# A change to a kernel

A Trainium2 kernel in Tile for eight cores. Each change is traced through the code before it is run; then its result is given, and at the end why.

## The inputs

From the reference program:

~~~python
kernel_name = 'mk_decoder_postln_d1_seqx_r4_e9d6dc'
~~~

The reference program's inputs, by name, type and shape, before any split over the cores:

~~~text
x: bfloat16 [8, 112, 256]
ctx_1024: bfloat16 [8, 375, 256]
L0_attn_qkv_w: bfloat16 [768, 256]
L0_attn_qkv_b: bfloat16 [768]
L0_attn_proj_w: bfloat16 [256, 256]
L0_attn_proj_b: bfloat16 [256]
L0_xattn_ln_gamma: bfloat16 [256]
L0_xattn_ln_beta: bfloat16 [256]
L0_xattn_w_q: bfloat16 [256, 1024]
L0_xattn_w_kv: bfloat16 [256, 2048]
L0_xattn_w_out: bfloat16 [1024, 256]
L0_xattn_b_out: bfloat16 [256]
L0_xattn_gate: bfloat16 [1]
L0_ffn_gate_w: bfloat16 [256, 8]
L0_ffn_ew1: bfloat16 [8, 256, 512]
L0_ffn_ew2: bfloat16 [8, 256, 512]
L0_ffn_ew3: bfloat16 [8, 512, 256]
L0_ffn_sw1: bfloat16 [256, 512]
L0_ffn_sw2: bfloat16 [256, 512]
L0_ffn_sw3: bfloat16 [512, 256]
~~~

## The kernel

This version passes the check below.

~~~python
import math
import numpy as np
import ml_dtypes
import concourse.bass as bass
import concourse.tile as tile
from concourse import mybir
BF = mybir.dt.bfloat16
F32 = mybir.dt.float32
F32R = mybir.dt.float32r
I32 = mybir.dt.int32
ACT = mybir.ActivationFunctionType
ALU = mybir.AluOpType
AX = mybir.AxisListType
ET = mybir.EngineType
EPS = 1e-5
LNEXP = "natural_log_exp_and_others"
SILU = "silu_and_others"
N = 112
HD = 16
KB = 125
P_CAP = 2.0**120
L_SCALE = 2.0**-64
RL_MAX = 35.0
RL_MIN = -80.0
O_MAX = 2.0**96
R_LIM = 1e30
def input_shard_spec():
    return {"ctx_1024": (("core_a", "core_b", "hbm"), None, None)}
def _consts():
    ident = np.eye(128, dtype=np.float32)
    perm = np.zeros((128, 160), np.float32)
    for t in range(2):
        for h in range(2):
            for d in range(16):
                r = h * 16 + d
                perm[t * 32 + r, t * 64 + r] = 1.0
                if d < 8:
                    perm[t * 32 + r + 8, t * 64 + 32 + r] = -1.0
                else:
                    perm[t * 32 + r - 8, t * 64 + 32 + r] = 1.0
    for i in range(32):
        perm[64 + i, 128 + i] = 1.0
    iota = np.tile(np.arange(8, dtype=np.float32)[None, :], (128, 1))
    inv = 1.0 / 10000.0 ** (np.arange(0, HD, 2, dtype=np.float32) / HD)
    fr = np.arange(N, dtype=np.float32)[:, None] * inv[None, :]
    emb = np.concatenate([fr, fr], axis=-1)
    cos = np.tile(np.cos(emb).T, (8, 1))
    sin = np.tile(np.sin(emb).T, (8, 1))
    m0 = ((np.arange(128) % 32) < 16).astype(np.float32)[:, None]
    cb = np.concatenate([ident, perm, iota], axis=1).astype(ml_dtypes.bfloat16)
    cf = np.concatenate([cos, sin, m0, 1.0 - m0], axis=1).astype(np.float32)
    return cb, cf
def kernel(tc, ins, outs):
    nc = tc.nc
    out = outs[0]
    cb_np, cf_np = _consts()
    cb_d = nc.inline_tensor(cb_np, name="cbf")
    cf_d = nc.inline_tensor(cf_np, name="cff")
    V, A, T, G = nc.vector, nc.scalar, nc.tensor, nc.gpsimd
    from contextlib import ExitStack
    with ExitStack() as es:
        P = es.enter_context(tc.tile_pool(name="main", bufs=1))
        PS = es.enter_context(tc.tile_pool(name="ps", bufs=1, space=bass.MemoryType.PSUM))
        def bank(i, shape, dt=F32):
            return PS.tile(shape, dt, tag=f"b{i}", bufs=1, name=f"bk{i}")
        def sb(shape, dt, nm, **kw):
            return P.tile(shape, dt, name=nm, **kw)
        x, ctx = ins["x"], ins["ctx_1024"]
        es.enter_context(
            tc.manual_schedule(engines={ET.PE, ET.Activation, ET.DVE, ET.Pool, ET.SP})
        )
        wz = sb([128, 512], BF, "wz")
        V.memset(wz[:], 0.0)
        ones = sb([128, 128], BF, "ones")
        V.memset(ones[:], 1.0)
        epsc = sb([128, 2], F32, "epsc")
        V.memset(epsc[:, 0:1], EPS)
        V.memset(epsc[:, 1:2], EPS * EPS / (1.0 + EPS))
        cb = sb([128, 296], BF, "cb")
        cf = sb([128, 226], F32, "cf")
        xs = sb([128, 7, 256], BF, "xs")
        xf = x.rearrange("b n d -> (b n) d").rearrange("(t p) d -> p t d", p=128)
        nc.sync.dma_start(out=xs[:, 0:4, :], in_=xf[:, 0:4, :])
        A.dma_start(out=cb[:], in_=cb_d[:, :])
        pid_s = nc.sync.partition_id()
        wqkv = sb([96, 256], BF, "wqkv")
        bqkv = sb([96, 1], BF, "bqkv")
        wv = ins["L0_attn_qkv_w"].rearrange("(s r) d -> s r d", s=3)
        bv = ins["L0_attn_qkv_b"].rearrange("(s r o) -> s r o", s=3, o=1)
        nc.sync.dma_start(out=wqkv[:], in_=wv[:, bass.ds(pid_s * 32, 32), :])
        A.dma_start(out=xs[:, 4:7, :], in_=xf[:, 4:7, :])
        nc.sync.dma_start(out=bqkv[:], in_=bv[:, bass.ds(pid_s * 32, 32), :])
        A.dma_start(out=cf[:], in_=cf_d[:, :])
        cx = sb([KB, 3, 256], BF, "cx")
        A.dma_start(out=cx[:], in_=ctx[0].rearrange("(p k) d -> p k d", k=3))
        wkv = sb([128, 2, 2048], BF, "wkv")
        wkv_r = ins["L0_xattn_w_kv"].rearrange("(k p) m -> p k m", p=128)
        nc.sync.dma_start(out=wkv[:, :, 0:1024], in_=wkv_r[:, :, 0:1024])
        nc.sync.dma_start(out=wkv[:, :, 1024:2048], in_=wkv_r[:, :, 1024:2048])
        wp = sb([128, 2, 256], BF, "wp")
        G.dma_start(out=wp[:], in_=ins["L0_attn_proj_w"].rearrange("(k p) m -> p k m", p=128))
        pb = sb([N, 256], BF, "pb")
        G.dma_start(out=pb[:], in_=ins["L0_attn_proj_b"].rearrange("(o d) -> o d", o=1).to_broadcast([N, 256]))
        gb = sb([128, 2, 2], BF, "gb")
        G.dma_start(out=gb[:, 0, :], in_=ins["L0_xattn_ln_gamma"].rearrange("(k p) -> p k", p=128))
        G.dma_start(out=gb[:, 1, :], in_=ins["L0_xattn_ln_beta"].rearrange("(k p) -> p k", p=128))
        xc = sb([N, 256], BF, "xc")
        nc.sync.dma_start(out=xc[:], in_=x[bass.ds(pid_s, 1), :, :].rearrange("o n d -> (o n) d"))
        wq = sb([128, 2, 1024], BF, "wq")
        nc.sync.dma_start(out=wq[:], in_=ins["L0_xattn_w_q"].rearrange("(k p) m -> p k m", p=128))
        wo = sb([128, 8, 256], BF, "wo")
        wo_r = ins["L0_xattn_w_out"].rearrange("(q t r d) m -> t r d q m", t=2, r=2, d=64)
        for t in range(2):
            for r in range(2):
                nc.sync.dma_start(out=wo[t * 64 : (t + 1) * 64].rearrange("d (q r) m -> r d q m", r=2)[r], in_=wo_r[t, r])
        w1 = sb([128, 9, 2, 512], BF, "w1")
        w2 = sb([128, 9, 2, 512], BF, "w2")
        w3 = sb([128, 9, 4, 256], BF, "w3")
        nc.sync.dma_start(out=w1[:, 8], in_=ins["L0_ffn_sw1"].rearrange("(k p) m -> p k m", p=128))
        nc.sync.dma_start(out=w2[:, 8], in_=ins["L0_ffn_sw2"].rearrange("(k p) m -> p k m", p=128))
        nc.sync.dma_start(out=w3[:, 8], in_=ins["L0_ffn_sw3"].rearrange("(k p) m -> p k m", p=128))
        for e0 in range(0, 8, 2):
            for (w, nm) in ((w1, "L0_ffn_ew1"), (w2, "L0_ffn_ew2"), (w3, "L0_ffn_ew3")):
                nc.sync.dma_start(
                    out=w[:, e0 : e0 + 2],
                    in_=ins[nm][e0 : e0 + 2].rearrange("e (k p) m -> p e k m", p=128),
                )
        ident = cb[:, 0:128]
        perm = cb[0:96, 128:288]
        cosT = cf[:, 0:112]
        sinT = cf[:, 112:224]
        A.preload_act_table_set(LNEXP)
        vx = sb([KB, 3, 16, 65], BF, "vx")
        wpp = sb([128, 2, 16, 32], BF, "wpp")
        vv = sb([N, 8, 2, 32], BF, "vv")
        for q in range(2):
            G.tensor_copy(wpp[:, :, :, q * 16 : q * 16 + 16], wp[:].rearrange("p k (j d) -> p k j d", d=16))
        gt = sb([N, 1], BF, "gt")
        G.dma_start(out=gt[:], in_=ins["L0_xattn_gate"].rearrange("(o d) -> o d", o=1).to_broadcast([N, 1]))
        bo = sb([N, 256], BF, "bo")
        G.dma_start(out=bo[:], in_=ins["L0_xattn_b_out"].rearrange("(o d) -> o d", o=1).to_broadcast([N, 256]))
        gw = sb([128, 2, 8], BF, "gw")
        G.dma_start(out=gw[:], in_=ins["L0_ffn_gate_w"].rearrange("(k p) m -> p k m", p=128))
        G.memset(vx[:, :, :, 64:65], 1.0)
        xpb = sb([N, 256], F32, "xpb")
        G.tensor_tensor(xpb[:], xc[:], pb[:], op=ALU.add)
        gwr = sb([128, 2, 8], F32R, "gwr")
        G.tensor_copy(gwr[:], gw[:])
        identf = sb([N, N], F32, "identf")
        G.tensor_copy(identf[:], ident[0:N, 0:N])
        iota8 = sb([N, 8], F32, "iota8")
        G.tensor_copy(iota8[:], cb[0:N, 288:296])
        gbf = sb([128, 2, 2], F32, "gbf")
        G.tensor_scalar(gbf[:, 0, :], gb[:, 0, :], (1.0 + EPS) ** -0.5, None, op0=ALU.mult)
        G.tensor_copy(gbf[:, 1, :], gb[:, 1, :])
        bad = sb([128, 2], BF, "bad")
        G.memset(bad[:], 0.0)
        dps = bank(5, [128, 512])
        def fill(n, c=512, p=None):
            d = dps if p is None else p
            for _ in range(n):
                T.matmul(d[:, d.shape[1] - c :], lhsT=wz[:, 0 : d.shape[0]], rhs=wz[:, 0:c], start=True, stop=True)
        fill(6)
        xT = sb([128, 2, 896], BF, "xT")
        for u in range(4):
            nt = 2 if u < 3 else 1
            pt = bank(u, [128, 2, 2, 128], BF)
            for j in range(nt):
                for k in range(2):
                    T.transpose(pt[:, k, j, :], xs[:, 2 * u + j, k * 128 : (k + 1) * 128], ident)
            o = xT[:, :, u * 256 : u * 256 + nt * 128].rearrange("p k (j t) -> p k j t", j=nt)
            if u % 2 == 0:
                V.tensor_copy(o, pt[:, :, 0:nt, :])
            else:
                A.copy(o, pt[:, :, 0:nt, :])
        wT = sb([128, 2, 160], BF, "wT")
        pw = bank(4, [128, 2, 160])
        for k in range(2):
            T.matmul(pw[:, k, :], lhsT=wqkv[:, k * 128 : (k + 1) * 128], rhs=perm, start=True, stop=True)
        A.copy(wT[:], pw[:])
        bq = sb([128, 4], F32, "bq")
        pbq = bank(5, [128, 4])
        for g in range(4):
            for t in range(4):
                T.matmul(pbq[g * 32 : (g + 1) * 32, t : t + 1], lhsT=perm[:, t * 32 : (t + 1) * 32], rhs=bqkv[:], start=True, stop=True)
        A.copy(bq[:], pbq[:])
        wpT = sb([128, 4, 256], F32R, "wpT")
        pw4 = bank(6, [128, 4, 256], BF)
        for a in range(4):
            for k in range(2):
                T.transpose(pw4[:, a, k * 128 : (k + 1) * 128], wpp[:, k, 4 * a : 4 * a + 4, :].rearrange("p j d -> p (j d)"), ident)
        V.tensor_scalar(wpT[:, 0:2], pw4[:, 0:2], L_SCALE, None, op0=ALU.mult)
        def qk_proj(bk, col):
            p = bank(bk, [128, 224])
            for k in range(2):
                for g in range(4):
                    T.matmul(
                        p[g * 32 : (g + 1) * 32, :],
                        lhsT=wT[:, k, col : col + 32],
                        rhs=xT[:, k, g * 224 : (g + 1) * 224],
                        start=(k == 0),
                        stop=(k == 1),
                    )
            return p
        def b2(ap):
            return ap.rearrange("p (b n) -> p b n", b=2)
        def rope(pa, pb_, t, r):
            ta = sb([128, 224], F32, f"ta{t}")
            V.scalar_tensor_tensor(b2(ta[:]), b2(pa[:]), bq[:, 2 * t : 2 * t + 1], cosT[:, None, :].to_broadcast([128, 2, 112]), op0=ALU.add, op1=ALU.mult)
            tb = sb([128, 224], F32, f"tb{t}")
            V.scalar_tensor_tensor(b2(tb[:]), b2(pb_[:]), bq[:, 2 * t + 1 : 2 * t + 2], sinT[:, None, :].to_broadcast([128, 2, 112]), op0=ALU.add, op1=ALU.mult)
            V.tensor_tensor(r[:], ta[:], tb[:], op=ALU.add)
        qa_ = qk_proj(7, 0)
        qb_ = qk_proj(0, 32)
        q0 = sb([128, 224], F32, "q0")
        rope(qa_, qb_, 0, q0)
        ka_ = qk_proj(1, 64)
        kb_ = qk_proj(2, 96)
        cT = sb([128, 2, 3, KB], BF, "cT")
        pc = bank(5, [128, 2, 3, 128], BF)
        for b in range(3):
            for k in range(2):
                T.transpose(pc[:, k, b, 0:KB], cx[:, b, k * 128 : (k + 1) * 128], ident[0:KB, 0:KB])
        A.copy(cT[:], pc[:, :, :, 0:KB])
        A.activation(wpT[:, 2:4], pw4[:, 2:4], ACT.Copy, scale=L_SCALE)
        kr = sb([128, 224], F32R, "kr")
        rope(ka_, kb_, 1, kr)
        qm = sb([128, 2, 224], F32R, "qm")
        A.activation(qm[:, 1, :], q0[:], ACT.Copy, scale=cf[:, 225:226])
        V.tensor_scalar(qm[:, 0, :], q0[:], cf[:, 224:225], None, op0=ALU.mult)
        pv = bank(3, [N, 8, 32])
        T.matmul(pv[:], lhsT=bqkv[:].to_broadcast([96, N]), rhs=perm[:, None, 128:160].to_broadcast([96, 8, 32]), start=True, stop=False)
        for b in range(8):
            for k in range(2):
                T.matmul(pv[:, b, :], lhsT=xT[:, k, b * N : (b + 1) * N], rhs=wT[:, k, 128:160], start=False, stop=(k == 1 and b == 7))
        pvr = pv[:].rearrange("p b (h d) -> p b h d", h=2)
        A.copy(vv[:, :, :, 0:16], pvr)
        V.tensor_tensor(vv[:, :, :, 16:32], pvr, vv[:, :, :, 0:16], op=ALU.subtract)
        kT = sb([128, 8, 375], BF, "kT")
        ring2 = [0]
        def nxt():
            ring2[0] += 1
            return 4 + ring2[0] % 2
        def kprep(m, eng):
            pk = bank(nxt(), [128, 375])
            for k in range(2):
                T.matmul(pk[:], lhsT=wkv[:, k, m * 128 : (m + 1) * 128], rhs=cT[:, k].rearrange("p b t -> p (b t)"), start=(k == 0), stop=(k == 1))
            if eng is A:
                A.copy(kT[:, m, :], pk[:])
            else:
                eng.tensor_copy(kT[:, m, :], pk[:])
        def vprep(b, hf, eng):
            pvx = bank(nxt(), [KB, 512])
            for k in range(2):
                T.matmul(pvx[:], lhsT=cT[:, k, b, :], rhs=wkv[:, k, 1024 + hf * 512 : 1536 + hf * 512], start=(k == 0), stop=(k == 1))
            o = vx[:, b, hf * 8 : hf * 8 + 8, 0:64]
            i_ = pvx[:].rearrange("p (h d) -> p h d", h=8)
            if eng is A:
                A.copy(o, i_)
            else:
                eng.tensor_copy(o, i_)
        eg = sb([N, 1], F32, "eg")
        tg = sb([N, 1], F32, "tg")
        def gate_prep():
            A.activation(eg[:], gt[:], ACT.Exp, scale=2.0)
            eg1 = sb([N, 1], F32, "eg1")
            V.tensor_scalar(eg1[:], eg[:], 1.0, None, op0=ALU.add)
            eg2 = sb([N, 1], F32, "eg2")
            V.reciprocal(eg2[:], eg1[:])
            V.tensor_scalar(tg[:], eg2[:], -2.0, 1.0, op0=ALU.mult, op1=ALU.add)
        flag, tiles = {}, {}
        def chain(safe):
            sfx = "s" if safe else ""
            def t_(shape, dt, nm, **kw):
                if nm not in tiles or kw:
                    tiles[nm] = sb(shape, dt, nm + sfx, **kw)
                return tiles[nm]
            def diag(nm, p):
                dg = t_([N, 4, N], BF, p)
                V.tensor_tensor(dg[:], ident[0:N, None, 0:N].to_broadcast([N, 4, N]), nm[:, :, None].to_broadcast([N, 4, N]), op=ALU.mult)
                return dg
            def stats(r, nm):
                st = t_([N, 6], F32, f"st{nm}")
                V.bn_stats(st[:], r[:])
                ag = t_([N, 2], F32, f"ag{nm}")
                V.bn_aggr(ag[:], st[:])
                return ag
            def rstd_of(ag, eps, nm):
                rs = t_([N, 1], F32, f"rs{nm}")
                ln = t_([N, 1], F32, f"ln{nm}")
                A.activation(ln[:], ag[:, 1:2], ACT.Ln, bias=epsc[0:N, 0:1] if eps == EPS else epsc[0:N, 1:2])
                A.activation(rs[:], ln[:], ACT.Exp, scale=-0.5)
                return rs
            if safe:
                A.preload_act_table_set(LNEXP)
            pT = t_([N, 2, 8, 112], BF, "pT")
            sbank = [7, 0, 6, 1]
            def smatmul(st, g, start):
                for b in range(2):
                    T.matmul(st[:, :, b, :], lhsT=kr[g * 32 : (g + 1) * 32, b * N : (b + 1) * N], rhs=qm[g * 32 : (g + 1) * 32, :, b * N : (b + 1) * N], start=start, stop=(start or b == 1))
            po = None
            rl = t_([128, 2, 224], F32, "rl")
            rc = t_([128, 2, 224], F32, "rc")
            oT = t_([128, 4, 112], F32R, "oT")
            def pvhalf(f):
                for c in range(4):
                    rhs = pT[:, :, 4 * f : 4 * f + 4, :].rearrange("p h b (i a c) -> p c a h (b i)", a=4, c=4)
                    for a in range(4):
                        T.matmul(sm[c * 32 : (c + 1) * 32, a, :, 4 * f : 4 * f + 4, :].rearrange("p h b i -> p h (b i)"), lhsT=ones[0:N, 0:32], rhs=rhs[:, c, a], start=True, stop=True)
                for b in range(4 * f, 4 * f + 4):
                    for h in range(2):
                        pg = pT[:, h, b, :].rearrange("p (i a c) -> p c a i", a=4, c=4)
                        for c in range(4):
                            T.matmul(po[c * 32 : (c + 1) * 32, :, h, b, :], lhsT=vv[:, b, h, :], rhs=pg[:, c], start=True, stop=True)
            def lnhalf(f):
                smv = sm[:, :, :, 4 * f : 4 * f + 4, :].rearrange("p a h b i -> p a h (b i)")
                rlv = rl[:, f].rearrange("p (a h r) -> p a h r", a=4, h=2)
                A.activation(rlv, smv, ACT.Ln, scale=L_SCALE)
                A.activation(rc[:, f], rl[:, f], ACT.Exp, scale=-1.0)
            def ohalf(f):
                oTv = oT[:].rearrange("p a (h b i) -> p a h b i", h=2, b=8)[:, :, :, 4 * f : 4 * f + 4, :].rearrange("p a h b i -> p a h (b i)")
                pov = po[:, :, :, 4 * f : 4 * f + 4, :].rearrange("p a h b i -> p a h (b i)")
                V.tensor_tensor(oTv, pov, rc[:, f].rearrange("p (a h r) -> p a h r", a=4, h=2), op=ALU.mult)
            def expo(g, st):
                pg = pT[:, :, 2 * g : 2 * g + 2, :]
                A.activation(pg, st[:], ACT.Exp, scale=0.25)
                if not safe:
                    V.tensor_scalar(pg, pg, P_CAP, None, op0=ALU.min)
            if safe:
                for g in range(4):
                    s = bank(4 + g % 2, [N, 2, 2, 112])
                    for h in range(2):
                        for b in range(2):
                            T.matmul(s[:, h, b, :], lhsT=qm[g * 32 : (g + 1) * 32, h, b * N : (b + 1) * N], rhs=kr[g * 32 : (g + 1) * 32, b * N : (b + 1) * N], start=True, stop=True)
                    nm = t_([N, 4], BF, f"nma{g}")
                    V.tensor_reduce(nm[:], s[:].rearrange("p h b k -> p (h b) k"), axis=AX.X, op=ALU.max, negate=True)
                    dg = diag(nm, f"dga{g}")
                    st = bank(sbank[g], [N, 2, 2, 112])
                    T.matmul(st[:].rearrange("p h b n -> p (h b n)"), lhsT=ones[0:N, 0:N], rhs=dg[:].rearrange("p j n -> p (j n)"), start=True, stop=False)
                    smatmul(st, g, False)
                    expo(g, st)
                po = bank(2, [128, 4, 2, 8, 7])
                sm = bank(3, [128, 4, 2, 8, 7])
                for f in range(2):
                    pvhalf(f)
                    lnhalf(f)
                    ohalf(f)
            else:
                sts = [bank(sbank[g], [N, 2, 2, 112]) for g in range(4)]
                for b in range(2):
                    for g in range(4):
                        T.matmul(sts[g][:, :, b, :], lhsT=kr[g * 32 : (g + 1) * 32, b * N : (b + 1) * N], rhs=qm[g * 32 : (g + 1) * 32, :, b * N : (b + 1) * N], start=True, stop=True)
                kprep(1, A)
                po = bank(2, [128, 4, 2, 8, 7])
                sm = bank(3, [128, 4, 2, 8, 7])
                expo(0, sts[0])
                expo(1, sts[1])
                kprep(2, V)
                pvhalf(0)
                expo(2, sts[2])
                expo(3, sts[3])
                kprep(3, V)
                lnhalf(0)
                pvhalf(1)
                lnhalf(1)
                ohalf(0)
                ohalf(1)
                kprep(4, A)
                kprep(5, A)
            pp = bank(7, [N, 256])
            for a in range(4):
                T.matmul(pp[:], lhsT=oT[:, a, :], rhs=wpT[:, a, :], start=(a == 0), stop=(a == 3))
            if not safe:
                kprep(6, V)
                vprep(0, 0, A)
                vprep(1, 0, A)
            r1 = t_([N, 256], F32, "r1")
            V.tensor_tensor(r1[:], pp[:], xpb[:], op=ALU.add)
            ag1 = stats(r1, "1")
            rsn = rstd_of(ag1, EPS * EPS / (1.0 + EPS), "n")
            if not safe:
                vprep(2, 0, A)
            xn = t_([N, 256], BF, "xn")
            V.tensor_scalar(xn[:], r1[:], ag1[:, 0:1], rsn[:], op0=ALU.subtract, op1=ALU.mult)
            pxn = bank(6, [128, 2, 128], BF)
            xnT = t_([128, 2, N], BF, "xnT")
            for k in range(2):
                T.transpose(pxn[:, k, 0:N], xn[:, k * 128 : (k + 1) * 128], ident[0:N, 0:N])
                V.tensor_scalar(xnT[:, k, :], pxn[:, k, 0:N], gbf[:, 0, k : k + 1], gbf[:, 1, k : k + 1], op0=ALU.mult, op1=ALU.add)
            qT = t_([128, 8, N], BF, "qT")
            for hf in range(2):
                pq = bank(7 - 4 * hf, [128, 4, N])
                for m in range(4):
                    for k in range(2):
                        T.matmul(pq[:, m, :], lhsT=wq[:, k, (hf * 4 + m) * 128 : (hf * 4 + m + 1) * 128], rhs=xnT[:, k, :], start=(k == 0), stop=(k == 1))
                if hf == 0:
                    A.copy(qT[:, 0:4, :], pq[:])
                else:
                    V.tensor_copy(qT[:, 4:8, :], pq[:])
            rs1 = rstd_of(ag1, EPS, "1")
            if not safe:
                gate_prep()
                kprep(7, V)
                vprep(0, 1, V)
                vprep(1, 1, V)
                vprep(2, 1, V)
            x1 = t_([N, 256], F32, "x1")
            V.tensor_scalar(x1[:], r1[:], ag1[:, 0:1], rs1[:], op0=ALU.subtract, op1=ALU.mult)
            xb1 = t_([N, 256], F32, "xb1")
            V.scalar_tensor_tensor(xb1[:], bo[:], tg[:], x1[:], op0=ALU.mult, op1=ALU.add)
            pout = bank(6, [N, 256])
            rv = t_([N, 16, 1], F32, "rv")
            px = t_([KB, 4, 3, 4, N], BF, "px")
            ring = [0]
            sring = [0, 1, 2, 3]
            dgs = {}
            def smax(G_):
                hf, par = G_ // 2, G_ % 2
                r0 = par * 64
                nm = t_([N, 4], BF, f"nmx{G_}")
                for j in range(4):
                    s = bank(j, [N, 375])
                    T.matmul(s[:], lhsT=qT[r0 : r0 + 64, 4 * hf + j, :], rhs=kT[r0 : r0 + 64, 4 * hf + j, :], start=True, stop=True)
                    V.tensor_reduce(nm[:, j : j + 1], s[:], axis=AX.X, op=ALU.max, negate=True)
                dgs[G_] = diag(nm, f"dgx{G_}")
            def xst(hf, b):
                sts = []
                for par in range(2):
                    st = bank(ring[0] % 4, [KB, 4, N])
                    ring[0] += 1
                    sts.append(st)
                    if safe:
                        T.matmul(st[:], lhsT=ones[0:N, 0:KB], rhs=dgs[2 * hf + par][:], start=True, stop=False)
                for j in range(4):
                    for par in range(2):
                        r0 = par * 64
                        T.matmul(
                            sts[par][:, j, :],
                            lhsT=kT[r0 : r0 + 64, 4 * hf + j, b * KB : (b + 1) * KB],
                            rhs=qT[r0 : r0 + 64, 4 * hf + j, :],
                            start=not safe,
                            stop=(not safe or j == 3),
                        )
                for par in range(2):
                    A.activation(px[:, 2 * hf + par, b], sts[par][:], ACT.Exp, scale=0.125)
            pvos = {}
            def xpv(G_, blks):
                hf, par = G_ // 2, G_ % 2
                if G_ not in pvos:
                    pvos[G_] = bank(4 + G_ % 2, [N, 4, 65])
                pvo = pvos[G_]
                for b in blks:
                    for j in range(4):
                        T.matmul(pvo[:, j, :], lhsT=px[:, G_, b, j, :], rhs=vx[:, b, hf * 8 + 2 * j + par, :], start=(b == 0 and j == 0), stop=(b == 2 and j == 3))
                if 2 not in blks:
                    return
                V.reciprocal(rv[:, 4 * G_ : 4 * G_ + 4, :], pvo[:, :, 64:65])
                ob = t_([N, 4, 64], BF, f"ob{G_}")
                V.tensor_tensor(ob[:], pvo[:, :, 0:64], rv[:, 4 * G_ : 4 * G_ + 4, :].to_broadcast([N, 4, 64]), op=ALU.mult)
                return ob
            def xwo(G_, ob):
                hf, par = G_ // 2, G_ % 2
                pot = bank(7, [128, 2, 128], BF)
                for k in range(2):
                    T.transpose(pot[:, k, 0:N], ob[:, 2 * k : 2 * k + 2, :].rearrange("p j d -> p (j d)"), ident[0:N, 0:N])
                ot = t_([128, 2, N], BF, f"ot{G_}")
                V.tensor_copy(ot[:], pot[:, :, 0:N])
                for k in range(2):
                    T.matmul(pout[:], lhsT=ot[:, k, :], rhs=wo[:, (2 * hf + k) * 2 + par, :], start=(G_ == 0 and k == 0), stop=(G_ == 3 and k == 1))
            if safe:
                for G_ in range(4):
                    smax(G_)
            xst(0, 0)
            xst(0, 1)
            xst(0, 2)
            xpv(0, (0, 1))
            xpv(1, (0, 1))
            xst(1, 0)
            ob0 = xpv(0, (2,))
            ob1 = xpv(1, (2,))
            xst(1, 1)
            xwo(0, ob0)
            xst(1, 2)
            xwo(1, ob1)
            xpv(2, (0, 1))
            xpv(3, (0, 1))
            ob2 = xpv(2, (2,))
            ob3 = xpv(3, (2,))
            xwo(2, ob2)
            xwo(3, ob3)
            r2 = t_([N, 256], F32, "r2")
            V.scalar_tensor_tensor(r2[:], pout[:], tg[:], xb1[:], op0=ALU.mult, op1=ALU.add)
            ag2 = stats(r2, "2")
            rs2 = rstd_of(ag2, EPS, "2")
            A.preload_act_table_set(SILU)
            x2 = t_([N, 256], F32, "x2")
            V.tensor_scalar(x2[:], r2[:], ag2[:, 0:1], rs2[:], op0=ALU.subtract, op1=ALU.mult)
            px2 = bank(7, [128, 2, N])
            x2T = t_([128, 2, N], BF, "x2T")
            x2R = t_([128, 2, N], F32R, "x2R")
            for k in range(2):
                T.transpose(px2[:, k, :], x2[:, k * 128 : (k + 1) * 128], identf[:])
            V.tensor_copy(x2T[:], px2[:])
            A.copy(x2R[:], px2[:])
            we = t_([N, 8], F32, "we")
            def gate_mm():
                plg = bank(7, [N, 8])
                for k in range(2):
                    T.matmul(plg[:], lhsT=x2R[:, k, :], rhs=gwr[:, k, :], start=(k == 0), stop=(k == 1))
                return plg
            def gating(plg):
                lg = t_([N, 8], F32, "lg")
                V.tensor_copy(lg[:], plg[:])
                m8 = t_([N, 8], F32, "m8")
                V.max(m8[:], lg[:])
                i8 = t_([N, 8], mybir.dt.uint32, "i8")
                V.max_index(i8[:], m8[:], lg[:])
                i8f = t_([N, 8], F32, "i8f")
                V.tensor_copy(i8f[:], i8[:])
                dd = t_([N, 1], F32, "dd")
                V.tensor_tensor(dd[:], m8[:, 0:1], m8[:, 1:2], op=ALU.subtract)
                th = t_([N, 1], F32, "th")
                A.activation(th[:], dd[:], ACT.Tanh, scale=0.5)
                p12 = t_([N, 2], F32, "p12")
                V.tensor_scalar(p12[:, 0:1], th[:], 0.5, 0.5, op0=ALU.mult, op1=ALU.add)
                V.tensor_scalar(p12[:, 1:2], th[:], -0.5, 0.5, op0=ALU.mult, op1=ALU.add)
                wa = t_([N, 8], F32, "wa")
                V.tensor_scalar(wa[:], iota8[:], i8f[:, 0:1], p12[:, 0:1], op0=ALU.is_equal, op1=ALU.mult)
                wb = t_([N, 8], F32, "wb")
                V.tensor_scalar(wb[:], iota8[:], i8f[:, 1:2], p12[:, 1:2], op0=ALU.is_equal, op1=ALU.mult)
                V.tensor_tensor(we[:], wa[:], wb[:], op=ALU.add)
            order = [8] + list(range(8))
            if safe:
                tiles.pop("sg")
                tiles.pop("hh")
                tiles.pop("accn")
            hhs = {}
            acc = [x2]
            def up(i):
                e = order[i]
                h1 = bank(i % 3, [128, 4, N])
                h2 = bank(3 + i % 3, [128, 4, N])
                for (h_, w_) in ((h1, w1), (h2, w2)):
                    for m in range(4):
                        for k in range(2):
                            T.matmul(h_[:, m, :], lhsT=w_[:, e, k, m * 128 : (m + 1) * 128], rhs=x2T[:, k, :], start=(k == 0), stop=(k == 1))
                sg = t_([128, 4, N], BF, "sg", bufs=3)
                A.activation(sg[:], h1[:], ACT.Silu)
                hh = t_([128, 4, N], BF, "hh", bufs=3)
                V.tensor_tensor(hh[:], h2[:], sg[:], op=ALU.mult)
                hhs[i] = hh
            def down(i):
                e = order[i]
                pe = bank(6 + i % 2, [N, 256])
                for k in range(4):
                    T.matmul(pe[:], lhsT=hhs[i][:, k, :], rhs=w3[:, e, k, :], start=(k == 0), stop=(k == 3))
                na = t_([N, 256], F32, "accn", bufs=2)
                if e == 8:
                    V.tensor_tensor(na[:], pe[:], acc[0][:], op=ALU.add)
                else:
                    V.scalar_tensor_tensor(na[:], pe[:], we[:, e : e + 1], acc[0][:], op0=ALU.mult, op1=ALU.add)
                acc[0] = na
            up(0)
            plg = gate_mm()
            gating(plg)
            up(1)
            down(0)
            if not safe:
                mx = sb([128, 4], F32, "mx")
                mg = sb([128, 3], F32, "mg")
                rlf = rl[:].rearrange("p f n -> p (f n)")
                V.tensor_reduce(mx[:, 0:1], rlf, axis=AX.X, op=ALU.max)
                V.tensor_reduce(mx[:, 1:2], rlf, axis=AX.X, op=ALU.min)
                V.tensor_reduce(mx[:, 2:3], oT[:].rearrange("p a n -> p (a n)").bitcast(F32), axis=AX.X, op=ALU.max, apply_absolute_value=True)
                V.tensor_scalar(mg[:, 0:1], mx[:, 0:1], RL_MAX, None, op0=ALU.is_le)
                V.tensor_scalar(mg[:, 1:2], mx[:, 1:2], RL_MIN, mg[:, 0:1], op0=ALU.is_ge, op1=ALU.mult)
                V.tensor_scalar(mg[:, 2:3], mx[:, 2:3], O_MAX, mg[:, 1:2], op0=ALU.is_le, op1=ALU.mult)
                V.tensor_scalar(bad[:, 0:1], mg[:, 2:3], 0.0, None, op0=ALU.is_equal)
            for i in range(2, 9):
                up(i)
                down(i - 1)
                if not safe and i == 3:
                    rvf = rv[:].rearrange("p h o -> p (h o)")
                    mh = sb([N, 4], F32, "mh")
                    V.tensor_reduce(mh[:, 0:1], rvf, axis=AX.X, op=ALU.max)
                    V.tensor_reduce(mh[:, 1:2], rvf, axis=AX.X, op=ALU.min)
                    V.tensor_scalar(mh[:, 2:3], mh[:, 0:1], R_LIM, None, op0=ALU.is_le)
                    V.tensor_scalar(mh[:, 3:4], mh[:, 1:2], 1.0 / R_LIM, mh[:, 2:3], op0=ALU.is_ge, op1=ALU.mult)
                    V.tensor_scalar(bad[0:N, 1:2], mh[:, 3:4], 0.0, None, op0=ALU.is_equal)
                if not safe and i == 4:
                    pfl = bank(7, [1, 2])
                    T.matmul(pfl[:], lhsT=ones[:, 0:1], rhs=bad[:], start=True, stop=True)
                    fs = sb([1, 1], F32, "fs")
                    V.tensor_reduce(fs[:], pfl[:], axis=AX.X, op=ALU.add)
                    fi = sb([1, 1], I32, "fi")
                    V.tensor_copy(fi[:], fs[:])
                    flag["fi"] = fi
            A.preload_act_table_set(LNEXP)
            down(8)
            if not safe:
                flag["r"] = nc.values_load(
                    flag["fi"][:],
                    engines=[ET.PE, ET.Activation, ET.DVE],
                    min_val=0,
                    max_val=384,
                    skip_runtime_bounds_check_because="a count of rows, only compared with zero",
                )
            ag3 = stats(acc[0], "3")
            rs3 = rstd_of(ag3, EPS, "3")
            V.tensor_scalar(y[:], acc[0][:], ag3[:, 0:1], rs3[:], op0=ALU.subtract, op1=ALU.mult)
        kprep(0, A)
        y = sb([N, 256], BF, "y")
        chain(False)
        with tc.If(flag["r"] > 0, preferred_fallthrough_block=False):
            chain(True)
        every = sb([N, 8, 256], BF, "every")
        with tc.collective(replica_groups=[list(range(8))], shared_outs=[every[:]], sems=1) as cc:
            (recv,) = cc.sems
            cc.remote_dma_broadcast_einops(every[:], y[:], remote_sem=recv, repeat="R p f -> S p R f")
            cc.wait_inc(recv, 16, acquire=[every[:]])
        nc.sync.dma_start(out=out.rearrange("b n d -> n b d"), in_=every[:])
~~~

## The check

Each version is built for the chip and then run in the instruction-level simulator with its race detector on. The run must end, and the outputs must be finite and agree with the reference within bounds. A version can fail by a data race, a semaphore race, a deadlock, NaN or inf, wrong values, a read of memory that it has not written, or a refusal by the build. The simulator fills memory that was never written with NaN and refuses most reads of bytes that still belong to an earlier tile. Tile gives a tile its slot at its first write; tiles of one tag take their slots in the order in which the code first writes them, while other ready work may be reordered; a deadlock over slots is found when the kernel is built. The race detector takes semaphore waits and drains, with what follows from them, as order. Queue order serves between TensorE's matmuls and transposes, except in the row-tile case below; on another engine it does not order a compute instruction's write after an earlier compute instruction's read, whatever the distance. It also counts as data races, when nothing orders them, two engines on one PSUM bank and 32-partition quadrant, reads included; two matmuls from different row tiles of one tiling mode into one bank and quadrant; and two Pool instructions in which different Q7 cores both read or both write the same 16 partitions, the cores being counted from each operand's start partition. A wait on an engine's compute instruction covers its earlier compute instructions. Most reads of SBUF or PSUM bytes last written under another tensor's name are refused, padding included.

## Change 1, to the kernel above

~~~diff
--- before.py
+++ after.py
@@ -178,18 +178,11 @@
         for k in range(2):
             T.matmul(pw[:, k, :], lhsT=wqkv[:, k * 128 : (k + 1) * 128], rhs=perm, start=True, stop=True)
         A.copy(wT[:], pw[:])
-        bq = sb([128, 4], F32, "bq")
-        pbq = bank(5, [128, 4])
-        for g in range(4):
-            for t in range(4):
-                T.matmul(pbq[g * 32 : (g + 1) * 32, t : t + 1], lhsT=perm[:, t * 32 : (t + 1) * 32], rhs=bqkv[:], start=True, stop=True)
-        A.copy(bq[:], pbq[:])
         wpT = sb([128, 4, 256], F32R, "wpT")
         pw4 = bank(6, [128, 4, 256], BF)
         for a in range(4):
             for k in range(2):
                 T.transpose(pw4[:, a, k * 128 : (k + 1) * 128], wpp[:, k, 4 * a : 4 * a + 4, :].rearrange("p j d -> p (j d)"), ident)
-        V.tensor_scalar(wpT[:, 0:2], pw4[:, 0:2], L_SCALE, None, op0=ALU.mult)
         def qk_proj(bk, col):
             p = bank(bk, [128, 224])
             for k in range(2):
@@ -212,6 +205,12 @@
             V.tensor_tensor(r[:], ta[:], tb[:], op=ALU.add)
         qa_ = qk_proj(7, 0)
         qb_ = qk_proj(0, 32)
+        bq = sb([128, 4], F32, "bq")
+        pbq = bank(5, [128, 4])
+        for g in range(4):
+            for t in range(4):
+                T.matmul(pbq[g * 32 : (g + 1) * 32, t : t + 1], lhsT=perm[:, t * 32 : (t + 1) * 32], rhs=bqkv[:], start=True, stop=True)
+        A.copy(bq[:], pbq[:])
         q0 = sb([128, 224], F32, "q0")
         rope(qa_, qb_, 0, q0)
         ka_ = qk_proj(1, 64)
@@ -222,12 +221,11 @@
             for k in range(2):
                 T.transpose(pc[:, k, b, 0:KB], cx[:, b, k * 128 : (k + 1) * 128], ident[0:KB, 0:KB])
         A.copy(cT[:], pc[:, :, :, 0:KB])
-        A.activation(wpT[:, 2:4], pw4[:, 2:4], ACT.Copy, scale=L_SCALE)
         kr = sb([128, 224], F32R, "kr")
         rope(ka_, kb_, 1, kr)
         qm = sb([128, 2, 224], F32R, "qm")
-        A.activation(qm[:, 1, :], q0[:], ACT.Copy, scale=cf[:, 225:226])
-        V.tensor_scalar(qm[:, 0, :], q0[:], cf[:, 224:225], None, op0=ALU.mult)
+        for h in range(2):
+            A.activation(qm[:, h, :], q0[:], ACT.Copy, scale=cf[:, 224 + h : 225 + h])
         pv = bank(3, [N, 8, 32])
         T.matmul(pv[:], lhsT=bqkv[:].to_broadcast([96, N]), rhs=perm[:, None, 128:160].to_broadcast([96, 8, 32]), start=True, stop=False)
         for b in range(8):
@@ -236,6 +234,8 @@
         pvr = pv[:].rearrange("p b (h d) -> p b h d", h=2)
         A.copy(vv[:, :, :, 0:16], pvr)
         V.tensor_tensor(vv[:, :, :, 16:32], pvr, vv[:, :, :, 0:16], op=ALU.subtract)
+        for t in range(2):
+            V.tensor_scalar(wpT[:, 2 * t : 2 * t + 2], pw4[:, 2 * t : 2 * t + 2], L_SCALE, None, op0=ALU.mult)
         kT = sb([128, 8, 375], BF, "kT")
         ring2 = [0]
         def nxt():
@@ -249,6 +249,9 @@
                 A.copy(kT[:, m, :], pk[:])
             else:
                 eng.tensor_copy(kT[:, m, :], pk[:])
+        def rfill(n):
+            d = bank(nxt(), [128, 512])
+            fill(n, 512, d)
         def vprep(b, hf, eng):
             pvx = bank(nxt(), [KB, 512])
             for k in range(2):
@@ -294,7 +297,7 @@
             if safe:
                 A.preload_act_table_set(LNEXP)
             pT = t_([N, 2, 8, 112], BF, "pT")
-            sbank = [7, 0, 6, 1]
+            sbank = [7, 0, 1, 6]
             def smatmul(st, g, start):
                 for b in range(2):
                     T.matmul(st[:, :, b, :], lhsT=kr[g * 32 : (g + 1) * 32, b * N : (b + 1) * N], rhs=qm[g * 32 : (g + 1) * 32, :, b * N : (b + 1) * N], start=start, stop=(start or b == 1))
@@ -350,44 +353,50 @@
                 for b in range(2):
                     for g in range(4):
                         T.matmul(sts[g][:, :, b, :], lhsT=kr[g * 32 : (g + 1) * 32, b * N : (b + 1) * N], rhs=qm[g * 32 : (g + 1) * 32, :, b * N : (b + 1) * N], start=True, stop=True)
-                kprep(1, A)
                 po = bank(2, [128, 4, 2, 8, 7])
                 sm = bank(3, [128, 4, 2, 8, 7])
                 expo(0, sts[0])
                 expo(1, sts[1])
-                kprep(2, V)
+                rfill(2)
+                kprep(1, V)
                 pvhalf(0)
+                rfill(1)
                 expo(2, sts[2])
                 expo(3, sts[3])
-                kprep(3, V)
                 lnhalf(0)
                 pvhalf(1)
+                kprep(2, V)
                 lnhalf(1)
+                rfill(2)
                 ohalf(0)
                 ohalf(1)
-                kprep(4, A)
-                kprep(5, A)
+                kprep(3, A)
             pp = bank(7, [N, 256])
             for a in range(4):
                 T.matmul(pp[:], lhsT=oT[:, a, :], rhs=wpT[:, a, :], start=(a == 0), stop=(a == 3))
             if not safe:
-                kprep(6, V)
-                vprep(0, 0, A)
-                vprep(1, 0, A)
+                kprep(4, A)
+                kprep(5, A)
             r1 = t_([N, 256], F32, "r1")
             V.tensor_tensor(r1[:], pp[:], xpb[:], op=ALU.add)
             ag1 = stats(r1, "1")
+            if not safe:
+                kprep(6, V)
             rsn = rstd_of(ag1, EPS * EPS / (1.0 + EPS), "n")
             if not safe:
-                vprep(2, 0, A)
+                vprep(0, 0, A)
+                vprep(1, 0, A)
             xn = t_([N, 256], BF, "xn")
             V.tensor_scalar(xn[:], r1[:], ag1[:, 0:1], rsn[:], op0=ALU.subtract, op1=ALU.mult)
-            pxn = bank(6, [128, 2, 128], BF)
             xnT = t_([128, 2, N], BF, "xnT")
             for k in range(2):
-                T.transpose(pxn[:, k, 0:N], xn[:, k * 128 : (k + 1) * 128], ident[0:N, 0:N])
-                V.tensor_scalar(xnT[:, k, :], pxn[:, k, 0:N], gbf[:, 0, k : k + 1], gbf[:, 1, k : k + 1], op0=ALU.mult, op1=ALU.add)
+                pxn = bank(6 - 6 * k, [128, 128], BF)
+                T.transpose(pxn[:, 0:N], xn[:, k * 128 : (k + 1) * 128], ident[0:N, 0:N])
+                V.tensor_scalar(xnT[:, k, :], pxn[:, 0:N], gbf[:, 0, k : k + 1], gbf[:, 1, k : k + 1], op0=ALU.mult, op1=ALU.add)
             qT = t_([128, 8, N], BF, "qT")
+            if not safe:
+                vprep(2, 0, A)
+                kprep(7, V)
             for hf in range(2):
                 pq = bank(7 - 4 * hf, [128, 4, N])
                 for m in range(4):
@@ -398,12 +407,6 @@
                 else:
                     V.tensor_copy(qT[:, 4:8, :], pq[:])
             rs1 = rstd_of(ag1, EPS, "1")
-            if not safe:
-                gate_prep()
-                kprep(7, V)
-                vprep(0, 1, V)
-                vprep(1, 1, V)
-                vprep(2, 1, V)
             x1 = t_([N, 256], F32, "x1")
             V.tensor_scalar(x1[:], r1[:], ag1[:, 0:1], rs1[:], op0=ALU.subtract, op1=ALU.mult)
             xb1 = t_([N, 256], F32, "xb1")
@@ -470,22 +473,37 @@
             if safe:
                 for G_ in range(4):
                     smax(G_)
+            def xfill(n):
+                if not safe:
+                    d = bank(7, [128, 512])
+                    fill(n, 512, d)
             xst(0, 0)
             xst(0, 1)
+            if not safe:
+                gate_prep()
+                vprep(0, 1, V)
+                vprep(1, 1, V)
             xst(0, 2)
+            if not safe:
+                vprep(2, 1, V)
             xpv(0, (0, 1))
             xpv(1, (0, 1))
             xst(1, 0)
+            xfill(1)
             ob0 = xpv(0, (2,))
             ob1 = xpv(1, (2,))
             xst(1, 1)
+            xfill(2)
             xwo(0, ob0)
             xst(1, 2)
+            xfill(1)
             xwo(1, ob1)
+            xfill(1)
             xpv(2, (0, 1))
             xpv(3, (0, 1))
             ob2 = xpv(2, (2,))
             ob3 = xpv(3, (2,))
+            xfill(1)
             xwo(2, ob2)
             xwo(3, ob3)
             r2 = t_([N, 256], F32, "r2")
@@ -493,17 +511,26 @@
             ag2 = stats(r2, "2")
             rs2 = rstd_of(ag2, EPS, "2")
             A.preload_act_table_set(SILU)
+            if not safe:
+                d = bank(0, [128, 512])
+                fill(11, 512, d)
+            x2b = t_([N, 256], BF, "x2b")
+            V.tensor_scalar(x2b[:], r2[:], ag2[:, 0:1], rs2[:], op0=ALU.subtract, op1=ALU.mult)
+            px2 = bank(7, [128, 2, 128], BF)
+            x2T = t_([128, 2, N], BF, "x2T")
+            for k in range(2):
+                T.transpose(px2[:, k, 0:N], x2b[:, k * 128 : (k + 1) * 128], ident[0:N, 0:N])
+            V.tensor_copy(x2T[:], px2[:, :, 0:N])
             x2 = t_([N, 256], F32, "x2")
             V.tensor_scalar(x2[:], r2[:], ag2[:, 0:1], rs2[:], op0=ALU.subtract, op1=ALU.mult)
-            px2 = bank(7, [128, 2, N])
-            x2T = t_([128, 2, N], BF, "x2T")
             x2R = t_([128, 2, N], F32R, "x2R")
-            for k in range(2):
-                T.transpose(px2[:, k, :], x2[:, k * 128 : (k + 1) * 128], identf[:])
-            V.tensor_copy(x2T[:], px2[:])
-            A.copy(x2R[:], px2[:])
             we = t_([N, 8], F32, "we")
             def gate_mm():
+                px2f = bank(6, [128, 2, N])
+                for k in range(2):
+                    T.transpose(px2f[:, k, :], x2[:, k * 128 : (k + 1) * 128], identf[:])
+                A.copy(x2R[:], px2f[:])
+                up(1)
                 plg = bank(7, [N, 8])
                 for k in range(2):
                     T.matmul(plg[:], lhsT=x2R[:, k, :], rhs=gwr[:, k, :], start=(k == 0), stop=(k == 1))
@@ -563,7 +590,6 @@
             up(0)
             plg = gate_mm()
             gating(plg)
-            up(1)
             down(0)
             if not safe:
                 mx = sb([128, 4], F32, "mx")
~~~

### Trace

1. The hunks in order.
 - Prep: `bq`/`pbq` (tag b5) move after `qb_`; the first `wpT` write is removed.
 - The ACT `wpT[:, 2:4]` write goes; both `qm` halves go to ACT with `cf[:, 224+h : 225+h]`.
 - Both `wpT` halves are now written by V after `vv`, reading `pw4` (b6).
 - `rfill(n)` is new: tag b4 or b5 through `nxt()`.
 - `sbank` becomes `[7, 0, 1, 6]`.
 - Chain: the `kprep`/`vprep` calls move; `pxn` is split into b6 (k=0) and b0 (k=1).
 - The block `gate_prep(); kprep(7, V); vprep(.,1,V)` after `rs1` is removed; `kprep(7, V)` goes before the loop that writes `qT`, and the rest goes among the `xst` calls.
 - `xfill` is new (b7); there is an 11-matmul fill in b0; `x2b` (BF) is new, `px2` becomes BF in b7, `px2f` is in b6.
 - `up(1)` moves into `gate_mm`.

2. `bq` and `rope`. The closure `rope` names `bq`, which is now assigned after the `def` but before `rope(qa_, qb_, 0, q0)`. `A.copy(bq[:], pbq[:])` precedes that call. On b5 the order is `dps` (fill), `pbq`, `pc`, then `kprep(0)`; each is finished in the text before the next is first written. Closed.

3. `qm`. h=0 uses column 224 (`m0`), and h=1 uses column 225 (`1.0 - m0`). Those are the former scales, and a [128,1] scale operand is legal on ACT. Closed by `np.concatenate([cos, sin, m0, 1.0 - m0]`.

4. `wpT`. t=0 covers 0:2 and t=1 covers 2:4, so all four slices are written before `pp`. `pw4` holds b6 until V reads it; the next b6 tile is `sts[3]`, later in the text. Does a bank order cross? No: `pw4`, `sts[3]`, `pxn` k=0, `pout`, `px2f`, `down(0)` follow one another, each last read before the next first write.

5. `sbank`. Row tile g still writes its own bank: g=0 to 7, 1 to 0, 2 to 1, 3 to 6. Four row tiles, four banks, so no two row tiles share a bank. Their former tenants `qa_`, `qb_`, `ka_`, `pw4` are read earlier by V. Closed.

6. The ring. `ring2` by hand: `kprep(0)` 1, bank 5; `rfill(2)` 2, bank 4; `kprep(1)` 3, bank 5; `rfill(1)` 4, bank 4; `kprep(2)` 5, bank 5; `rfill(2)` 6, bank 4; `kprep(3)` 7, bank 5; `kprep(4)` 8, bank 4; `kprep(5)` 9, bank 5; `kprep(6)` 10, bank 4; `vprep(0,0)` 11, bank 5; `vprep(1,0)` 12, bank 4; `vprep(2,0)` 13, bank 5; `kprep(7)` 14, bank 4; `vprep(0,1)` 15, bank 5; `vprep(1,1)` 16, bank 4; `vprep(2,1)` 17, bank 5. Then `pvos[0]` takes bank 4 and `pvos[1]` bank 5. Every tenant is read before the next is written. A fill tile has no reader, and its output [128, 512] fp32 is exactly one 2 KiB bank, the limit the Trainium skill's PSUM page gives for one matmul.

7. Coverage of `kT` and `vx`. Indices m = 0..7 are each written once, all before `xst(0, 0)`. `vx` hf=0 for b = 0, 1, 2 is written before `xpv(0, ...)`, and hf=1 before `xpv(2, (0, 1))`. The moves keep those producers ahead of their readers.

8. `gate_prep`. It is the sole writer of `tg`: `V.tensor_scalar(tg[:], eg2[:], -2.0, 1.0, ...)`. Its new place is after `xst(0, 1)`. Who reads `tg`? Two lines: `V.scalar_tensor_tensor(r2[:], pout[:], tg[:], xb1[:], ...)`, which is later, and `V.scalar_tensor_tensor(xb1[:], bo[:], tg[:], x1[:], op0=ALU.mult, op1=ALU.add)`. The second stands directly after `xb1 = t_([N, 256], F32, "xb1")`. Did it move too? The hunk `-398,12 +407,6` ends at an offset of +3, and the next, `-470 +473`, begins at an offset of +3, so the lines between them are unchanged. The `xb1` line therefore still precedes `pout`, `xst` and the new `gate_prep()`.

9. Following step 8 on the first pass, `chain(False)`. `tg = sb([N, 1], F32, "tg")` only names a tile, and nothing writes it before. V runs in the order written, since `manual_schedule` includes `ET.DVE`. The read of `tg` in `xb1` thus comes before the first write, and the tile has no slot or contents by then. No dependency can turn a later write into a producer of an earlier read. The fault does not depend on timing. Were the build to give it an address, the bytes would be unwritten NaN and `xb1`, `r2` and `y` would follow; in `chain(True)` `tg` would be written, but that pass comes afterwards.

10. `pxn`. Each tile is [128, 128] BF; the transpose fills 0:N with N=112, an even unit-step run, and V reads 0:N of all 128 partitions. b0's former tenant `sts[1]` is read by `expo(1, ...)`. Closed.

11. `xfill` in b7: `pq` hf=0 is read by `A.copy(qT[:, 0:4, :]`; fills then alternate with `pot`. `pot` of `xwo(0)` is read by V within `xwo` before the next fill. The b0 fill of 11 follows the last `xst`, whose tiles ACT has read, and precedes `up(0)`'s `h1` in b0. Closed.

12. The tail. `x2b` is written before its transposes, `px2` BF matches `ident`'s BF, and `x2T` is copied before `up(0)`. `px2f` in b6 comes after `pout`'s last read in `r2` and is read by `A.copy(x2R[:]` before `down(0)`. `up` is defined before `gate_mm()` is called. `up(1)` uses b1 and b4, whose earlier tenants `xst` and `pvos[2]` are finished. `acc = [x2]` still finds the F32 `x2`. Closed.

13. Weighing. The PSUM tag order, row tiles and other moved producers hold. One fault stands, certain on every schedule: `xb1` reads `tg` before `gate_prep` writes it for the first time. NaN would only be its consequence. The forecast is a refused read of memory never written.

Verdict before the run: it reads memory that it has not written, or goes out of bounds (chance of passing: 3 in 100).

### Result

The version read memory that it had not written, or went out of bounds.

~~~text
concourse.bass_interp.WorkerFailure: Worker process crashed during simulation: 1 (exit code 1), 2 (exit code 1), 3 (exit code 1), 4 (exit code 1), 5 (exit code 1), 6 (exit code 1), 7 (exit code 1), 8 (exit code 1)
Worker 1 raised RuntimeError: Attempt to read data for sbuf tensor tg_335 (id: 51) accessed memory that's uninitialized
(The other workers' errors are in this exception's `raised`, and on stderr.)
~~~

## Trying a fix

Step 9 already found it. The refused tensor `tg_335` is `tg`, 335 being the suffix of its instance name and 51 its id. All eight workers crashed; only Worker 1's text is printed. `gate_prep()` must again precede the `xb1` line, so it goes directly after `rs1`.

~~~diff
--- before.py
+++ after.py
@@ -408,4 +408,6 @@
                     V.tensor_copy(qT[:, 4:8, :], pq[:])
             rs1 = rstd_of(ag1, EPS, "1")
+            if not safe:
+                gate_prep()
             x1 = t_([N, 256], F32, "x1")
             V.tensor_scalar(x1[:], r1[:], ag1[:, 0:1], rs1[:], op0=ALU.subtract, op1=ALU.mult)
@@ -481,5 +483,4 @@
             xst(0, 1)
             if not safe:
-                gate_prep()
                 vprep(0, 1, V)
                 vprep(1, 1, V)
~~~

The first pass now writes `tg` before `xb1` reads it, and the second pass keeps that value. `gate_prep` touches no PSUM and its move adds no tile; its `Exp` uses the set already loaded, and ACT issues it before V needs `eg`. The three `vprep` calls stay put, so the ring still ends at 17. The crash may have hidden a later fault in the new fills, `pxn` or the `px2f` order, though the recount of those banks found none. Chance of passing: 91 in 100.

The patched version passed the check.

The run confirms that the write of `tg` now precedes its first read, in the simulator; the patched version was not run on a chip. The patch cures the fault. It gives up the change's late place for `gate_prep()` and keeps its other moves, none of which was tested alone. Moving the `xb1` line below the late call, before `r2`, was another place to mend (not run).

## Why change 1 failed

The deciding rule, that a read must follow a write of those bytes, comes from the message and the stated check. A later write cannot be the producer of an earlier read.

Before the change, the `gate_prep()` call between `rs1` and `x1` put the write ahead of both readers in the written order of VectorE.

Without such a check, `xb1`, `r2` and `y` could be computed from a wrong gate (not run).

The trace in hindsight. The forecast was right. Step 8 decided it, with the sole writer of `tg` and the hunk offsets; step 9 gave the consequence.

Step 6 recounts correctly: 17 ring uses, the last in bank 5. Step 10 holds: `sbank[1]` is 0, so `sts[1]` was b0's former tenant.

Two side remarks of step 9 do not hold. It says that the tile has no slot, but the simulator was already reading `tg_335` as an SBUF tensor, so the build had placed it. It lets NaN flow into `xb1`, `r2` and `y`, but the read itself was refused, as step 13 forecast.

Step 11 is loose in "fills then alternate with `pot`": in b7 two fill tiles come before the first `pot`, one before the second and two before the third, and none stands between the last two. Its conclusion is not affected.

The patched version keeps the new fills, the bank order and the place of `up(1)`, and it passed with all of them together, in the simulator.

To carry over. When a helper call that writes a tile is moved later among other work, list every reader of that tile, including unchanged lines outside the diff's hunks, and check that the first one still comes after the write.
